# A change to a kernel

A Trainium2 kernel in raw Bass. Each change is traced through the code before it is run; then its result is given, and at the end why.

## The inputs

The reference program's inputs, by name, type and shape:

~~~text
L0_attn_x: float32 [2, 1024, 256]
L0_attn_Wq: float32 [256, 256]
L0_attn_Wk: float32 [256, 256]
L0_attn_Wv: float32 [256, 256]
L0_attn_Wo: float32 [256, 256]
L0_ffn_w_gate_up: float32 [2048, 256]
L0_ffn_w_down: float32 [256, 1024]
L1_attn_Wq: float32 [2048, 256]
L1_attn_Wk: float32 [512, 256]
L1_attn_Wv: float32 [512, 256]
L1_attn_Wo: float32 [256, 2048]
L1_attn_Wkc: float32 [32, 128]
L1_attn_Wgslc: float32 [16, 256]
L1_attn_Wgswa: float32 [16, 256]
L1_ffn_w_gate: float32 [1024, 256]
L1_ffn_w_up: float32 [1024, 256]
L1_ffn_w_down: float32 [256, 1024]
L2_attn_W_in: float32 [256, 4640]
L2_attn_b_in: float32 [4640]
L2_attn_conv_w: float32 [2560, 4]
L2_attn_conv_b: float32 [2560]
L2_attn_A_log: float32 [32]
L2_attn_D_param: float32 [32]
L2_attn_dt_bias: float32 [32]
L2_attn_norm_w: float32 [2048]
L2_attn_W_out: float32 [2048, 256]
L2_attn_b_out: float32 [256]
L2_attn_mup_vector: float32 [4640]
L2_ffn_w1: float32 [704, 256]
L2_ffn_w2: float32 [704, 256]
L2_ffn_w3: float32 [256, 704]
L3_attn_Ws: float32 [256, 32]
L3_attn_Wa: float32 [256, 32]
L3_attn_Wo: float32 [256, 256]
L3_attn_bo: float32 [256]
L3_ffn_router_w: float32 [256, 16]
L3_ffn_W1: float32 [16, 256, 512]
L3_ffn_W2: float32 [16, 512, 256]
~~~

## The kernel

This version passes the check below. Parts that the changes do not touch are left out, as marked.

~~~python
import numpy as np
from contextlib import ExitStack
import concourse.bass as bass
from concourse import mybir
F32 = mybir.dt.float32
U32 = mybir.dt.uint32
I32 = mybir.dt.int32
F32R = mybir.dt.float32r
ALU = mybir.AluOpType
ACT = mybir.ActivationFunctionType
AX = mybir.AxisListType
T = 2048
NT = 16
D = 256
NEG = -1.0e30
X0, XNT0, CONST0, WA0, WF0, WK0, EX0, END = 0, 4096, 8192, 9216, 22224, 28672, 52000, 53200
# ... lines 17 to 19 left out
class Signal:
    def __init__(self, sem, base):
        self.sem, self.base = sem, base
class Waits:
    def __init__(self, engine):
        self.engine, self.had = engine, {}
    def wait_ge(self, signal, n):
        n = n + signal.base if n > 0 else 0
        if n > self.had.get(signal.sem.name, 0):
            self.had[signal.sem.name] = n
            self.engine.wait_ge(signal.sem, n)
class Slots:
    def __init__(self, n):
        self.n, self.at, self.freed = n, -1, [None] * n
    def take(self, name, count):
        self.at = (self.at + 1) % self.n
        before, self.freed[self.at] = self.freed[self.at], (name, count)
        return self.at, before
class Order:
    def __init__(self):
        self.steps, self.count, self.no = [], {}, {}
    def add(self, *step):
        n = self.count.get(step[0], 0)
        self.count[step[0]] = n + 1
        self.no[step] = n
        self.steps.append(step)
class Tally:
    def __init__(self):
        self.n, self.at = 0, {}
    def add(self, *key):
        self.n += 1
        self.at[key] = self.n
class Net:
    def __init__(self, nc, ctx, ins, outs):
# ... lines 54 to 57 left out
        with nc.sbuf_tensor("back", [128, END - R0], F32) as self.back:
            pass
        self.rounded = ctx.enter_context(nc.sbuf_tensor("rounded", [128, END - R0], F32R))
        self.PS = ctx.enter_context(nc.psum_tensor("ps", [128, 8, 512], F32))
# ... lines 62 to 64 left out
        self.X = self.sb(X0, 16, 256)
        self.XNT = self.sb(XNT0, 2, 2048)
        self.ident = self.sb(CONST0, 128)
# ... lines 68 to 73 stand in the diff
            self.sems[name] = self.ctx.enter_context(self.nc.semaphore(name))
            self.made[name] = 0
        base = self.made[name]
        self.made[name] += total
        return Signal(self.sems[name], base)
# ... lines 79 to 91 left out
    def sb(self, at, *shape):
        if at >= R0:
            return self.view(self.back, at - R0, shape)
        return self.view(self.front, at, shape)
class Stage:
    def pe(self, e, w):
        pass
    def act(self, e, w):
        pass
    def dve(self, e, w):
        pass
    def pool(self, e, w):
        pass
    def sp(self, e, w):
        pass
class Barrier(Stage):
    def __init__(self, net):
        self.all = net.flag("all_done", 4)
    def pe(self, e, w):
        e.drain().then_inc(self.all.sem, 1)
        w.wait_ge(self.all, 4)
    def act(self, e, w):
        e.drain().then_inc(self.all.sem, 1)
        w.wait_ge(self.all, 4)
    def dve(self, e, w):
        e.drain().then_inc(self.all.sem, 1)
        w.wait_ge(self.all, 4)
    def pool(self, e, w):
        e.drain().then_inc(self.all.sem, 1)
        w.wait_ge(self.all, 4)
    def sp(self, e, w):
        w.wait_ge(self.all, 4)
class Begin(Stage):
    def __init__(self, net):
        self.net = net
        self.x = [net.flag("x_in%d" % g, 16) for g in range(4)]
        self.blank = net.flag("blank", 2)
        self.const = net.flag("consts", 2)
    def pe(self, e, w):
        w.wait_ge(self.const, 2)
    def act(self, e, w):
        w.wait_ge(self.const, 2)
    def dve(self, e, w):
        w.wait_ge(self.const, 2)
    def pool(self, e, w):
# ... lines 137 to 142 stand in the diff
        e.affine_select(out=k.ident, in_=k.ident, compare_op=ALU.not_equal, fill=1.0, base=0, pattern=[[-1, 128]],
                        channel_multiplier=1).then_inc(self.const.sem, 1)
        e.affine_select(out=k.mask, in_=k.mask, compare_op=ALU.is_ge, fill=NEG, base=0, pattern=[[-1, 128]],
                        channel_multiplier=1).then_inc(self.const.sem, 1)
        w.wait_ge(self.const, 2)
    def sp(self, e, w):
        for g in range(4):
            x = slice(4 * g, 4 * g + 4)
            e.dma_start(self.net.X[:, x, :], self.net.ins["x"][:, x, :]).then_inc(self.x[g].sem, 16)
class Load(Stage):
    def __init__(self, net, name, pairs, more=0):
        self.net, self.pairs = net, pairs
        self.total = 16 * (len(pairs) + more)
        self.arrived = net.flag(name, self.total)
    def sp(self, e, w):
# ... lines 158 to 199 stand in the diff
            e.bn_stats(self.st[:, i, :], X[:, i, :]).then_inc(self.stat.sem, 1)
# ... lines 201 to 234 stand in the diff
        self.m = net.flag("f_mul", 32)
        self.d = net.flag("f_down", 8)
        self.x = net.flag("f_added", 8)
    def pe(self, e, w):
        PS, XNT = self.net.PS, self.net.XNT
        w.wait_ge(self.load.arrived, self.load.total)
        for step in self.order.steps:
            n = self.order.no[step]
            if step[0] == "up":
# ... lines 244 to 246 left out
                for k in range(2):
                    t = e.matmul(PS[:, n % 2, :], self.Wgu[:, k, f * 128:f * 128 + 128], XNT[:, k, tok],
                                 start=(k == 0), stop=(k == 1))
                t.then_inc(self.g.sem, 1)
                w.wait_ge(self.m, n - 1)
                for k in range(2):
# ... lines 253 to 273 stand in the diff
            n = self.order.no[step]
            if step[0] == "up":
                _, tt, f = step
                w.wait_ge(self.s, n + 1)
                w.wait_ge(self.u, n + 1)
# ... lines 279 to 290 stand in the diff
        self.blank = net.flag("z_blank", 1)
        self.done = net.flag("z_done", 2)
    def dve(self, e, w):
        e.memset(self.h.KS.bitcast(F32), 0.0).then_inc(self.blank.sem, 1)
    def pool(self, e, w):
        net, h = self.net, self.h
# ... lines 297 to 302 left out
        e.drain().then_inc(self.done.sem, 1)
# ... lines 304 to 309 left out
class Heads0(Stage):
    def __init__(self, net):
        self.net = net
        sb, sbr = net.sb, net.sbr
# ... lines 314 to 317 left out
        self.Wd = sb(WA0 + 3072, 8, 256)
# ... lines 319 to 327 left out
        at = WK0
# ... lines 329 to 333 left out
        self.work = at + 19200
        self.PT = [sb(at + 19200 + 2048 * i, 4, 512) for i in range(2)]
        self.load = Load(net, "w_attn", [(self.W[0][0], "l0_wq"), (self.W[0][1], "l0_wqs"), (self.W[1][0], "l0_wk"),
                                         (self.W[1][1], "l0_wks"), (self.Wv, "l0_wv"), (self.Wo, "l0_wo"),
                                         (self.Tc, "l0_tc"), (self.Ts, "l0_ts")])
    def plan(self, net, ffn):
        self.ffn = ffn
        order = self.order = Order()
# ... lines 342 to 393 left out
        for step in order.steps:
# ... lines 395 to 449 left out
        i, before = self.slot[key]
# ... lines 451 to 467 left out
    def pe(self, e, w):
        net, PS, XNT, P = self.net, self.net.PS, self.net.XNT, self.products
        w.wait_ge(self.load.arrived, self.load.total)
        w.wait_ge(self.scaled, 2)
        for step in self.order.steps:
# ... lines 473 to 568 left out
    def act(self, e, w):
        PS, A = self.net.PS, self.activations
# ... lines 571 to 573 left out
        for step in self.order.steps:
# ... lines 575 to 620 left out
    def dve(self, e, w):
        D, X = self.results, self.net.X
        w.wait_ge(self.load.arrived, self.load.total)
        for step in self.order.steps:
# ... lines 625 to 687 left out
    def pool(self, e, w):
        G = self.pooled
        for step in self.order.steps:
# ... lines 691 to 721 left out
        for step in self.order.steps:
# ... lines 723 to 728 left out
class Heads1(Stage):
    def __init__(self, net):
        self.net = net
        sb = net.sb
# ... lines 733 to 737 left out
        self.tmp = [sb(EX0 + 512 * i, 512) for i in range(2)]
# ... lines 739 to 744 left out
        work = WK0 + 13568
# ... lines 746 to 749 left out
        self.load = Load(net, "w_attn", [(self.Wk, "l1_wk"), (self.Wv, "l1_wv"), (self.Tc, "l1_tc"), (self.Ts, "l1_ts"),
                                         (self.Wg, "l1_wg"), (self.Wq, "l1_wq")])
        self.late = Load(net, "w_attn_out", [(self.Wo, "l1_wo")])
    def plan(self, net, ffn, Wd):
        self.ffn, self.Wd = ffn, Wd
        order = self.order = Order()
# ... lines 756 to 758 left out
        def beside(G, qt):
# ... lines 760 to 770 left out
        rest, now, end = [], [], None
        for n, (G, qt) in enumerate(units):
            for h in range(4):
# ... lines 774 to 777 left out
                if h == 0:
# ... lines 779 to 781 left out
                    now, rest = now[:cut], now[cut:]
# ... lines 783 to 797 left out
        for step in order.steps:
# ... lines 799 to 857 left out
        before = self.slot[key][1]
# ... lines 859 to 871 left out
    def turned(self, step):
# ... lines 873 to 877 left out
    def pe(self, e, w):
        net, PS, XNT, P = self.net, self.net.PS, self.net.XNT, self.products
        w.wait_ge(self.load.arrived, self.load.total)
        for step in self.order.steps:
# ... lines 882 to 944 left out
    def act(self, e, w):
        PS, A = self.net.PS, self.activations
        for step in self.order.steps:
# ... lines 948 to 980 left out
    def dve(self, e, w):
        X, D = self.net.X, self.results
        for step in self.order.steps:
# ... lines 984 to 1035 left out
    def pool(self, e, w):
        S = self.pooled
        for step in self.order.steps:
            kind = step[0]
            if kind == "proj":
# ... lines 1041 to 1044 left out
                e.tensor_tensor(dst, dst, self.tmp[self.order.no[step] % 2], ALU.add).then_inc(S.sem, 1)
# ... lines 1046 to 1054 left out
    def sp(self, e, w):
        w.wait_ge(self.products, self.pn["score", 55, 3])
        e.dma_start(self.Wd, self.net.ins["l1_wd"]).then_inc(self.ffn.arrived.sem, 16)
class Clear(Stage):
    def __init__(self, net):
        self.net = net
        self.zero = net.sb(CONST0 + 784, 128)
        self.blank = net.flag("clear_blank", 1)
        self.done = net.flag("clear_done", 16)
    def pool(self, e, w):
        e.memset(self.zero, 0.0).then_inc(self.blank.sem, 1)
# ... lines 1066 to 1069 left out
class Mamba(Stage):
    def __init__(self, net):
        self.net = net
        sb, m = net.sb, net.misc
        self.Win = sb(WA0, 2, 4640)
        self.Wout = sb(WA0 + 9280, 16, 256)
# ... lines 1076 to 1081 left out
        self.vec = sb(m, 204)
        v = self.vec
        self.mup, self.bin, self.cw, self.cb, self.Dv, self.nw = (v[:, 0:36], v[:, 36:72], v[:, 72:152], v[:, 152:172],
                                                                  v[:, 172:188], v[:, 188:204])
        self.bm = sb(m + 204, 36)
        self.dv = sb(m + 240, 4, 32)
        self.bout = sb(WK0 + 20000, 256)
        self.BC = sb(WK0, 4, 1024)
        self.BT = sb(WK0 + 4096, 8, 256)
        self.RAW = sb(WK0 + 6144, 2, 1032)
        self.XC = [sb(WA0 + 13376, 2, 1024), sb(WK0 + 8208, 2, 1024)]
        self.sq = [sb(WA0 + 16192 + 512 * i, 512) for i in range(2)]
        self.rs = [sb(EX0 + 1024 + 8 * i, 8) for i in range(2)]
        self.mhalf = sb(EX0 + 1048, 8)
        self.pair = net.sbr(EX0 + 1056, 64)
        self.XD = sb(WK0 + 10256, 8, 256)
        self.LT = sb(WK0 + 12304, 4, 8, 128)
        self.Y = sb(WK0 + 16400, 2, 1024)
        self.CP = sb(WK0 + 18448, 1024)
        self.R = net.sbr(WK0 + 19472, 2048)
        self.Z = [sb(WK0 + 21520 + 512 * i, 512) for i in range(2)]
# ... lines 1103 to 1110 stand in the diff
        self.read = net.flag("b_read", 1)
    def dve(self, e, w):
        m = self.mem
        w.wait_ge(m.load.arrived, m.load.total)
        e.tensor_tensor(m.bm, m.bin, m.mup, ALU.mult)
        e.drain().then_inc(self.read.sem, 1)
    def pool(self, e, w):
        net, m = self.net, self.mem
        for i in range(4):
            e.tensor_copy(m.ident4[:, i * 128:i * 128 + 128], net.ident)
        w.wait_ge(m.load.arrived, m.load.total)
        w.wait_ge(self.read, 1)
        for i in range(NT):
            e.tensor_tensor(net.X[:, i, :], net.X[:, i, :], m.bout, ALU.add)
class MambaSteps(Stage):
    def __init__(self, net, mem):
        self.net, self.m = net, mem
        s = net.flag
        self.mm = s("d_mm", 1)
        self.lin = s("d_lin", 5)
        self.exp = s("d_exp", 2)
        self.chain = s("d_chain", 24)
        self.a_in = s("d_a_in", 1)
        self.a = s("d_a", 1)
        self.turned = s("d_turned", 4)
        self.r = s("d_rows", 4)
        self.prod = s("d_products", 17)
        self.high = s("d_high", 4)
# ... lines 1139 to 1144 stand in the diff
                             start=(k == 0), stop=(k == 1))
        t.then_inc(self.mm.sem, 1)
        w.wait_ge(self.a, 1)
        W1 = net.sb(WK0 + 512, 16, 32)
        for j in range(4):
            w.wait_ge(self.r, j - 1)
            for i in range(4):
                t = e.transpose(net.PS[0:32, 2 + j % 2, i * 128:i * 128 + 128], W1[:, j * 4 + i, :], net.ident)
            t.then_inc(self.turned.sem, 1)
    def act(self, e, w):
        net, m = self.net, self.m
        W1, W2 = net.sb(WK0 + 512, 16, 32), net.sb(WK0 + 1024, 16, 32)
        w.wait_ge(self.lin, 5)
        e.activation(W2, W1, ACT.Exp).then_inc(self.exp.sem, 1)
        e.activation(m.dv[:, 3, :], m.dv[:, 3, :], ACT.Exp).then_inc(self.exp.sem, 1)
        w.wait_ge(self.a_in, 1)
        e.activation(W1, W1, ACT.Exp, scale=-1.0).then_inc(self.a.sem, 1)
        rows = net.sb(WK0 + 12304, 2048)
        w.wait_ge(self.prod, 17)
        for j in range(4):
            o = slice(j * 512, j * 512 + 512)
            e.activation(m.R[0:64, o], rows[0:64, o], ACT.Copy).then_inc(self.high.sem, 1)
    def dve(self, e, w):
        net, m = self.net, self.m
# ... lines 1169 to 1186 left out
        e.reciprocal(W[3], W[3]).then_inc(c.sem, 1)
# ... lines 1188 to 1206 left out
        for j in range(4):
            w.wait_ge(self.turned, j + 1)
            e.tensor_copy(R[0:32, j * 512:j * 512 + 512], net.PS[0:32, 2 + j % 2, :]).then_inc(self.r.sem, 1)
        w.wait_ge(self.r, 4)
        for i in range(16):
# ... lines 1212 to 1217 stand in the diff
            e.tensor_scalar(m.Wout[:, k, :], m.Wout[:, k, :], m.nw[:, k:k + 1], None, ALU.mult)
        w.wait_ge(self.prod, 17)
        for j in range(4):
            o = slice(j * 512, j * 512 + 512)
            w.wait_ge(self.high, j + 1)
            e.tensor_tensor(m.R[64:128, o], R[0:64, o], m.R[0:64, o], ALU.subtract)
    def pool(self, e, w):
        m, ident = self.m, self.net.ident
        e.memset(m.mhalf, -0.5)
        e.tensor_tensor(m.pair, ident[:, 0:64], ident[:, 64:128], ALU.add)
        e.memset(m.RAW[:, :, 0:3], 0.0)
class MambaScan(Stage):
    def __init__(self, net, mem):
        self.net, self.m = net, mem
        order = self.order = Order()
# ... lines 1233 to 1273 left out
        for step in order.steps:
# ... lines 1275 to 1328 left out
    A, B, S, Y = (0, 1), (2, 3, 4), 7, (5, 6)
# ... lines 1330 to 1336 left out
        i, before = self.slot[key]
# ... lines 1338 to 1346 left out
    def pe(self, e, w):
        net, m, P = self.net, self.m, self.products
        ident, XNT = net.ident, net.XNT
        S = net.PS[:, self.S, 0:256].rearrange("p (c d) -> p c d", c=4)
        for step in self.order.steps:
# ... lines 1352 to 1455 left out
    def act(self, e, w):
        net, m, A = self.net, self.m, self.activations
        for step in self.order.steps:
            kind = step[0]
            if kind == "raw":
# ... lines 1461 to 1465 left out
                for tt in range(2):
                    w.wait_ge(self.products, self.pn[step + (tt,)])
                    e.activation(m.RAW[:, i % 2, 3 + tt * 512:3 + tt * 512 + 512], self.bank(step + (tt,), self.A),
                                 ACT.Identity, scale=m.mup[:, tile:tile + 1],
                                 bias=m.bm[:, tile:tile + 1]).then_inc(A.sem, 1)
# ... lines 1471 to 1481 left out
            elif kind == "gate":
# ... lines 1483 to 1487 left out
                e.activation(m.Z[s], self.bank(step, self.A), ACT.Silu, scale=m.mup[:, tile:tile + 1],
                             bias=m.bm[:, tile:tile + 1]).then_inc(A.sem, 1)
# ... lines 1490 to 1499 left out
    def dve(self, e, w):
        net, m, D = self.net, self.m, self.results
        S = net.PS[:, self.S, 0:256].rearrange("p (c d) -> p c d", c=4)
        for step in self.order.steps:
            kind = step[0]
            if kind not in ("raw", "first", "tap", "bt"):
# ... lines 1506 to 1508 left out
                four = slice(c4 * 4, c4 * 4 + 4)
# ... lines 1510 to 1598 left out
        net, m, G = self.net, self.m, self.pooled
        for step in self.order.steps:
# ... lines 1601 to 1639 left out
        for step in self.order.steps:
# ... lines 1641 to 1654 left out
class Quantize(Stage):
    def __init__(self, net, mem, scan):
        self.net, self.m, self.scan = net, mem, scan
        self.XH, self.XL = net.sbr(R0, 2, 2048), net.sbr(R0 + 4096, 2, 2048)
        self.Q12 = net.sbr(R0 + 8192, 2, 1408)
        self.Q3 = net.sbr(R0 + 11008, 6, 256)
        self.st = net.sb(WA0, 8)
        self.w3 = net.flag("w_ffn3", 16)
        self.high = net.flag("q_high", 8)
        self.sum = net.flag("q_sum", 3)
        self.all = net.flag("q_all", 3)
        self.gam = net.flag("q_gamma", 3)
        self.thr = net.flag("q_half", 6)
        self.low = net.flag("q_low", 3)
    def pe(self, e, w):
        for n in range(3):
            w.wait_ge(self.sum, n + 1)
            w.wait_ge(self.gam, n - 1)
            e.matmul(self.net.PS[:, n % 2, 0:1], self.net.ones, self.st[:, n:n + 1], start=True,
                     stop=True).then_inc(self.all.sem, 1)
    def act(self, e, w):
        for i in range(8):
            tt, k = i // 2, i % 2
            tok = slice(tt * 512, tt * 512 + 512)
            e.activation(self.XH[:, k, tok], self.net.XNT[:, k, tok], ACT.Copy).then_inc(self.high.sem, 1)
    def dve(self, e, w):
        net, m, st = self.net, self.m, self.st
        w.wait_ge(self.scan.w12, 16)
# ... lines 1683 to 1698 left out
    def pool(self, e, w):
        for i in range(8):
            tt, k = i // 2, i % 2
            tok = slice(tt * 512, tt * 512 + 512)
            w.wait_ge(self.high, i + 1)
            e.tensor_tensor(self.XL[:, k, tok], self.net.XNT[:, k, tok], self.XH[:, k, tok], ALU.subtract)
# ... lines 1705 to 1723 stand in the diff
        self.d, self.x = s("t_down", 8), s("t_added", 8)
    @staticmethod
    def rows(f):
        return 64 if f == 5 else 128
    def pe(self, e, w):
        PS, q = self.net.PS, self.q
        XP = (q.XH, q.XL)
        for step in self.order.steps:
            n = self.order.no[step]
            if step[0] == "up":
# ... lines 1734 to 1740 left out
                t.then_inc(self.g.sem, 1)
                w.wait_ge(self.m, n - 1)
                for k in range(4):
# ... lines 1744 to 1763 stand in the diff
            w.wait_ge(self.m, n - 2)
            e.activation(self.tmp[n % 3][:r, :], self.net.PS[:r, n % 2, :], ACT.Sigmoid).then_inc(self.s.sem, 1)
            w.wait_ge(self.m, n + 1)
            w.wait_ge(self.d, 2 * (tt - 1))
            e.activation(self.H[tt % 2][:r, 0, f, :], self.prod[n % 3][:r, :], ACT.Copy).then_inc(self.hi.sem, 1)
    def dve(self, e, w):
        X, PS = self.net.X, self.net.PS
        for step in self.order.steps:
            n = self.order.no[step]
            if step[0] == "up":
                r = self.rows(step[2])
                w.wait_ge(self.s, n + 1)
                w.wait_ge(self.u, n + 1)
# ... lines 1777 to 1790 stand in the diff
            w.wait_ge(self.d, 2 * (tt - 1))
            e.tensor_tensor(self.H[tt % 2][:r, 1, f, :], self.prod[n % 3][:r, :], self.H[tt % 2][:r, 0, f, :],
                            ALU.subtract).then_inc(self.lo.sem, 1)
class Memory3:
    def __init__(self, net):
        sb = net.sb
# ... lines 1797 to 1799 left out
        self.bo = sb(P0 + 640, 256)
        self.Wr = sb(P0 + 896, 2, 16)
        self.XN = sb(P0 + 1024, 16, 256)
        self.QT, self.KT = sb(P0 + 5120, 1024), sb(P0 + 6144, 1024)
        self.AW = P0 + 7168
        self.MW = MW = self.AW + 3584
# ... lines 1806 to 1810 left out
        self.load = Load(net, "w_attn", [(self.Wsa, "l3_wsa"), (self.Wo, "l3_wo"), (self.bo, "l3_bo"),
                                         (self.Wr, "l3_wr")])
    def row(self, n, i):
        return bass.IndirectOffsetOnAxis(ap=self.idx[:, n, i:i + 1].bitcast(U32), axis=0)
class LoadExperts(Stage):
    def __init__(self, net, first, last, signal=None):
        self.net, self.first, self.last = net, first, last
        self.arrived = signal or net.flag("w_experts", 32 * 16)
        self.after = None
    def sp(self, e, w):
        if self.after:
            w.wait_ge(*self.after)
        for x in range(self.first, self.last):
            at = EW0 + 2048 * x if x < 14 else XNT0 + 2048 * (x - 14)
            e.dma_start(self.net.sbw(at, 2, 512), self.net.ins["l3_w1"][:, x]).then_inc(self.arrived.sem, 16)
            e.dma_start(self.net.sbw(at + 1024, 4, 256), self.net.ins["l3_w2"][:, x]).then_inc(self.arrived.sem, 16)
# ... lines 1827 to 1841 stand in the diff
        MW, sb = mem.MW, net.sb
        self.tables = [sb(MW + 256 * i, 16, 16) for i in range(6)]
        self.base = sb(MW + 1536, 17, 16)
        self.M8, self.I8 = sb(MW + 1808, 16, 8), sb(MW + 1936, 16, 8)
        self.IF = sb(MW + 2064, 16, 2)
        self.io, self.io128, self.io47 = sb(MW + 2096, 16), sb(MW + 2112, 16), sb(MW + 2128, SLOTS)
# ... lines 1848 to 1869 left out
    def pe(self, e, w):
        net, m = self.net, self.m
        PS = net.PS
        w.wait_ge(m.load.arrived, m.load.total)
# ... lines 1874 to 1878 left out
        for tt in range(4):
# ... lines 1880 to 1888 left out
    def act(self, e, w):
        m, PS = self.m, self.net.PS
        for tt in range(4):
            r = slice(32 * (tt // 2), 32 * (tt // 2) + 32)
            kb = slice((tt % 2) * 512, (tt % 2) * 512 + 512)
            w.wait_ge(self.qk, tt + 1)
            e.activation(m.QT[r, kb], PS[0:32, tt, :], ACT.Copy)
            e.activation(m.KT[r, kb], PS[32:64, tt, :], ACT.Copy,
                         scale=float(np.float32(1.0 / np.sqrt(32)))).then_inc(self.qkd.sem, 1)
        w.wait_ge(self.gap, 1)
        e.activation(m.PR[:, :, 1], m.PR[:, :, 1], ACT.Exp).then_inc(self.gexp.sem, 1)
    def dve(self, e, w):
        net, m, c = self.net, self.m, self.chain
        PS = net.PS
# ... lines 1903 to 1937 left out
        e.tensor_tensor(self.st0, self.inc, self.ne, ALU.subtract).then_inc(c.sem, 1)
# ... lines 1939 to 1948 left out
        e.tensor_reduce(self.fidx[:, 1, :], O2, AX.X, ALU.add).then_inc(self.found.sem, 1)
# ... lines 1950 to 1955 left out
        e.tensor_reduce(self.ft, self.big, AX.X, ALU.add).then_inc(k.sem, 1)
# ... lines 1957 to 1969 left out
        e.reciprocal(m.PR[:, :, 0], m.PR[:, :, 0]).then_inc(k.sem, 1)
        w.wait_ge(k, 8)
        e.tensor_tensor(m.PR[:, :, 1], m.PR[:, :, 1], m.PR[:, :, 0], ALU.mult).then_inc(self.shares.sem, 1)
    def pool(self, e, w):
        m = self.m
        for dst, step, n in ((self.io, 1, 16), (self.io128, 128, 16), (self.io47, 1, SLOTS)):
# ... lines 1976 to 1982 left out
        w.wait_ge(self.clear.done, 16)
        for i in range(NT):
# ... lines 1985 to 1992 stand in the diff
            order.add("score", qt)
            for s in ready:
                order.add(*s)
            ready = [("turn", qt, j) for j in range(min(2, qt + 1))]
# ... lines 1997 to 2021 left out
    def pe(self, e, w):
        net, m, PS = self.net, self.m, self.net.PS
        r = slice(32 * self.b, 32 * self.b + 32)
        w.wait_ge(self.router.qkd, 4)
        for step in self.order.steps:
# ... lines 2027 to 2060 left out
    def act(self, e, w):
        PS = self.net.PS
        for step in self.order.steps:
            kind, qt = step[:2]
            n = self.order.no[step]
            if kind == "score":
# ... lines 2067 to 2069 left out
                if qt > 1:
                    w.wait_ge(self.tu, self.order.no["turn", qt - 2, qt - 2] + 1)
# ... lines 2072 to 2074 left out
            elif kind == "turn" and n % 2 == 0:
                w.wait_ge(self.tu, n + 1)
                w.wait_ge(self.mu, n - 3)
                e.activation(self.PT[n % 4], PS[:, 4 + n % 3, 0:128], ACT.Copy).then_inc(self.eva.sem, 1)
            elif kind == "tail":
                w.wait_ge(self.n2, qt + 1)
                e.activation(self.nb[qt % 2][:, 256:512], PS[:, 7, 0:256], ACT.Copy).then_inc(self.nc.sem, 1)
    def dve(self, e, w):
        net, m, PS, X = self.net, self.m, self.net.PS, self.net.X
        for step in self.order.steps:
# ... lines 2085 to 2087 left out
            if kind == "score":
# ... lines 2089 to 2092 left out
                if qt > 1:
                    w.wait_ge(self.tu, self.order.no["turn", qt - 2, qt - 2] + 1)
                e.tensor_reduce(st[:, 0, 0:1], s[:, :nk], AX.X, ALU.max, negate=True).then_inc(self.mx.sem, 1)
# ... lines 2096 to 2099 left out
            elif kind == "tail":
                nb = self.nb[qt % 2]
                w.wait_ge(self.ex, qt + 1)
                e.reciprocal(st[:, 2, 0:1], st[:, 1, 0:1]).then_inc(self.rc.sem, 1)
                w.wait_ge(self.rc, qt + 1)
                w.wait_ge(self.mu, self.order.no["mul", qt, qt] + 1)
                w.wait_ge(self.nw, qt - 1)
# ... lines 2107 to 2112 stand in the diff
                    w.wait_ge(self.router.shares, 1)
                    w.wait_ge(self.got[qt - 4], 128)
                    w.wait_ge(self.nx, qt + 1)
                    for i in range(4 * qt - 16, 4 * qt - 12):
                        e.scalar_tensor_tensor(X[:, i, :], m.YT[:, 0, i, :], m.PR[:, i, 0:1], X[:, i, :], ALU.mult,
# ... lines 2118 to 2121 left out
    def pool(self, e, w):
        m = self.m
        if self.b == 1:
            for i in range(NT):
                for n in range(2):
                    e.indirect_dma_start(m.YT[:, n, i, :], None, self.net.yg,
                                         m.row(n, i)).then_inc(self.got[i // 4].sem, 16)
class Experts(Stage):
    def __init__(self, net, mem, router, weights):
        self.net, self.m, self.router, self.weights = net, mem, router, weights
        at = mem.MW
# ... lines 2133 to 2140 left out
        self.xp, self.xt, self.up, self.si = s("e_x_turned", SLOTS), s("e_xt", SLOTS), s("e_up", SLOTS), s("e_silu", SLOTS)
        self.hp, self.ht, self.dn, self.yc = s("e_h_turned", SLOTS), s("e_ht", SLOTS), s("e_down", SLOTS), s("e_y", SLOTS)
    def pe(self, e, w):
        net, m, PS = self.net, self.m, self.net.PS
        whole = net.whole
        col = {}
        w.wait_ge(self.router.cols, 1)
        w.wait_ge(self.weights.arrived, 32 * 16)
# ... lines 2149 to 2182 left out
    def act(self, e, w):
        PS = self.net.PS
        for n in range(-1, SLOTS + 1):
# ... lines 2186 to 2191 left out
            if s >= 0:
                w.wait_ge(self.dn, s + 1)
                w.wait_ge(self.out[s % 3], 16 * (s // 3))
                e.activation(self.Yb[s % 3], PS[:, 6 + s % 2, 0:256], ACT.Copy).then_inc(self.yc.sem, 1)
    def dve(self, e, w):
        PS = self.net.PS
        for n in range(-2, SLOTS):
            s = n + 2
            if s < SLOTS:
                w.wait_ge(self.xp, s + 1)
                w.wait_ge(self.up, s - 2)
# ... lines 2203 to 2208 left out
    def sp(self, e, w):
        xg, yg = self.net.xg, self.net.yg
        w.wait_ge(self.router.sent, 32 * 16)
# ... lines 2212 to 2222 left out
class Stored(Stage):
    def __init__(self, net, experts):
        self.x = experts
    def pool(self, e, w):
        for i in range(3):
            w.wait_ge(self.x.out[i], 16 * len(range(i, SLOTS, 3)))
class End(Stage):
    def __init__(self, net):
        self.net = net
        self.out = net.flag("out", 16)
    def sp(self, e, w):
        e.dma_start(self.net.outs["out"], self.net.X).then_inc(self.out.sem, 16)
        w.wait_ge(self.out, 16)
def stages(net):
    start = Begin(net)
    out = [start]
    h = Heads0(net)
    Wgu, Wd = net.sb(WF0, 2, 2048), net.sb(WF0 + 4096, 8, 256)
    f = Load(net, "w_ffn", [(Wgu, "l0_wgu")], 1)
# ... lines 2242 to 2269 stand in the diff
        net = Net(nc, ctx, ins, outs)
        block = ctx.enter_context(nc.Block())
# ... lines 2272 to 2300 left out
def rope(n, d):
    inv = (np.float32(1.0) / np.power(np.float32(10000.0), np.arange(d // 2, dtype=np.float32) / np.float32(d // 2)))
    ang = np.arange(n, dtype=np.float32)[:, None] * inv.astype(np.float32)[None, :]
    return np.cos(ang).T.astype(np.float32), np.sin(ang).T.astype(np.float32)
def layout(i):
# ... lines 2306 to 2308 left out
    turned = (h + np.concatenate([np.arange(8, 16), np.arange(8)])[None]).ravel()
# ... lines 2310 to 2351 left out
def kernel(**inputs):
# ... lines 2353 to 2357 left out
    ins = {k: nc.dram_tensor(k, v.shape, mybir.dt.from_np(v.dtype), kind="ExternalInput").ap()
           for k, v in arrays.items()}
    outs = {"out": nc.dram_tensor("out", (128, 16, 256), F32, kind="ExternalOutput").ap()}
# ... lines 2361 to 2363 left out
~~~

## The check

Each version is built for the chip and then run in the instruction-level simulator with its race detector on. The run must end, and the outputs must be finite and agree with the reference within bounds. A version can fail by a data race, a semaphore race, a deadlock, NaN or inf, wrong values, a read of memory that it has not written, or a refusal by the build. The simulator fills memory that was never written with NaN and refuses most reads of bytes that still belong to an earlier tile.

## Change 1, to the kernel above

~~~diff
--- before.py
+++ after.py
@@ -68,6 +68,7 @@
         self.mask = self.sb(CONST0 + 128, 128)
         self.ones = self.sb(CONST0 + 256, 128)
         self.eps = self.sb(CONST0 + 384, 1)
+        self.mhalf = self.sb(CONST0 + 388, 4)
         self.misc = CONST0 + 400
     def flag(self, name, total):
         if name not in self.sems:
@@ -137,6 +138,7 @@
         k = self.net
         e.memset(k.ones, 1.0)
         e.memset(k.eps, 1e-5)
+        e.memset(k.mhalf, -0.5)
         e.memset(k.ident, 0.0).then_inc(self.blank.sem, 1)
         e.memset(k.mask, 0.0).then_inc(self.blank.sem, 1)
         w.wait_ge(self.blank, 2)
@@ -158,42 +160,43 @@
         for dst, src in self.pairs:
             e.dma_start(dst, self.net.ins[src]).then_inc(self.arrived.sem, 16)
 class Norm(Stage):
-    def __init__(self, net, XN=None, work=WK0, x=None):
-        self.net, self.XN, self.x = net, XN, x
+    def __init__(self, net, XN=None, work=WK0, x=None, inside=False):
+        self.net, self.XN, self.x, self.inside = net, XN, x, inside
         self.st = net.sb(work, 16, 6)
         self.mv = net.sb(work + 96, 16, 2)
         self.sd = net.sb(work + 128, 16)
         self.tmp = [net.sb(work + 256 + 256 * i, 256) for i in range(8)]
         self.stat = net.flag("n_stat", 16)
         self.mean = net.flag("n_mean", 16)
+        self.add = net.flag("n_eps", 4 if inside else 0)
         self.root = net.flag("n_root", 4)
-        self.inv = net.flag("n_inv", 4)
+        self.inv = net.flag("n_inv", 0 if inside else 4)
         self.xn = net.flag("n_xn", 16)
         self.turned = net.flag("n_turned", 16)
         self.out = net.flag("n_out", 4)
     def row(self, i):
         return self.tmp[i % 8] if self.XN is None else self.XN[:, i, :]
-    def pe(self, e, w):
-        for i in range(NT):
+    def banks(self, g):
+        at = 6 if self.inside else 2 * g
+        return self.net.PS[:, at:at + 2, :]
+    def pe_turn(self, e, w, g):
+        if self.inside:
+            w.wait_ge(self.out, g)
+        for i in range(4 * g, 4 * g + 4):
             w.wait_ge(self.xn, i + 1)
             for c in range(2):
-                o = self.net.PS[:, 2 * (i // 4) + c, (i % 4) * 128:(i % 4) * 128 + 128]
-                t = e.transpose(o, self.row(i)[:, c * 128:c * 128 + 128], self.net.ident)
+                t = e.transpose(self.banks(g)[:, c, (i % 4) * 128:(i % 4) * 128 + 128],
+                                self.row(i)[:, c * 128:c * 128 + 128], self.net.ident)
             t.then_inc(self.turned.sem, 1)
     def act_root(self, e, w, g):
         w.wait_ge(self.mean, 4 * g + 4)
         e.activation(self.sd[:, 4 * g:4 * g + 4], self.mv[:, 4 * g:4 * g + 4, 1], ACT.Sqrt,
                      bias=self.net.eps).then_inc(self.root.sem, 1)
-    def act(self, e, w):
-        self.act_root(e, w, 0)
-        for g in range(4):
-            if g < 3:
-                self.act_root(e, w, g + 1)
-            w.wait_ge(self.turned, 4 * g + 4)
-            e.activation(self.net.XNT[:, :, g * 512:g * 512 + 512], self.net.PS[:, 2 * g:2 * g + 2, :],
-                         ACT.Copy).then_inc(self.out.sem, 1)
+    def act_out(self, e, w, g):
+        w.wait_ge(self.turned, 4 * g + 4)
+        e.activation(self.net.XNT[:, :, g * 512:g * 512 + 512], self.banks(g), ACT.Copy).then_inc(self.out.sem, 1)
     def dve_stats(self, e, w, g):
-        X = self.net.X
+        X, four = self.net.X, slice(4 * g, 4 * g + 4)
         if self.x:
             w.wait_ge(self.x[g], 16)
         for i in range(4 * g, 4 * g + 4):
@@ -201,34 +204,57 @@
         for i in range(4 * g, 4 * g + 4):
             w.wait_ge(self.stat, i + 1)
             e.bn_aggr(self.mv[:, i, :], self.st[:, i, :]).then_inc(self.mean.sem, 1)
+        if self.inside:
+            w.wait_ge(self.mean, 4 * g + 4)
+            e.tensor_scalar(self.sd[:, four], self.mv[:, four, 1], 1e-5, None, ALU.add).then_inc(self.add.sem, 1)
+    def dve_rows(self, e, w, g):
+        sd = self.sd[:, 4 * g:4 * g + 4]
+        w.wait_ge(self.root, g + 1)
+        if not self.inside:
+            e.reciprocal(sd, sd).then_inc(self.inv.sem, 1)
+            w.wait_ge(self.inv, g + 1)
+        w.wait_ge(self.mean, 4 * g + 4)
+        for i in range(4 * g, 4 * g + 4):
+            if self.XN is None:
+                w.wait_ge(self.turned, i - 7)
+            e.tensor_scalar(self.row(i), self.net.X[:, i, :], self.mv[:, i, 0:1], self.sd[:, i:i + 1],
+                            ALU.subtract, ALU.mult).then_inc(self.xn.sem, 1)
+    def pool_root(self, e, w, g):
+        sd = self.sd[:, 4 * g:4 * g + 4]
+        w.wait_ge(self.add, g + 1)
+        e.tensor_tensor(sd, sd, self.net.mhalf, ALU.pow).then_inc(self.root.sem, 1)
+    def pe(self, e, w):
+        for g in range(4):
+            self.pe_turn(e, w, g)
+    def act(self, e, w):
+        self.act_root(e, w, 0)
+        for g in range(4):
+            if g < 3:
+                self.act_root(e, w, g + 1)
+            self.act_out(e, w, g)
     def dve(self, e, w):
         self.dve_stats(e, w, 0)
         for g in range(4):
             if g < 3:
                 self.dve_stats(e, w, g + 1)
-            sd = self.sd[:, 4 * g:4 * g + 4]
-            w.wait_ge(self.root, g + 1)
-            e.reciprocal(sd, sd).then_inc(self.inv.sem, 1)
-            w.wait_ge(self.inv, g + 1)
-            w.wait_ge(self.mean, 4 * g + 4)
-            for i in range(4 * g, 4 * g + 4):
-                if self.XN is None:
-                    w.wait_ge(self.turned, i - 7)
-                e.tensor_scalar(self.row(i), self.net.X[:, i, :], self.mv[:, i, 0:1], self.sd[:, i:i + 1],
-                                ALU.subtract, ALU.mult).then_inc(self.xn.sem, 1)
+            self.dve_rows(e, w, g)
 class Ffn(Stage):
-    def __init__(self, net, Wgu, Wd, load, work=WK0):
-        self.net, self.Wgu, self.Wd, self.load = net, Wgu, Wd, load
+    def __init__(self, net, Wgu, Wd, load, norm, work=WK0):
+        self.net, self.Wgu, self.Wd, self.load, self.norm = net, Wgu, Wd, load, norm
         self.tmp = [net.sb(work + 512 * i, 512) for i in range(3)]
         self.H = [net.sb(work + 1536 + 4096 * i, 8, 512) for i in range(2)]
         self.order = Order()
         for tt in range(5):
-            if tt < 4:
-                for f in range(8):
-                    self.order.add("up", tt, f)
-            if tt > 0:
-                for i in (0, 2):
-                    self.order.add("down", tt - 1, i)
+            rest = [[("down", tt - 1, 0), ("down", tt - 1, 2), ("stats", tt - 1)], [("rows", tt - 1)],
+                    [("turn", tt - 1)], [("out", tt - 1)]] if tt else [[]] * 4
+            for f in range(8 if tt < 4 else 0):
+                self.order.add("up", tt, f)
+                if f in (2, 4, 5, 6):
+                    for s in rest.pop(0):
+                        self.order.add(*s)
+            for r in rest:
+                for s in r:
+                    self.order.add(*s)
         self.g = net.flag("f_gate", 32)
         self.u = net.flag("f_up", 32)
         self.s = net.flag("f_silu", 32)
@@ -253,21 +279,27 @@
                     t = e.matmul(PS[:, 2 + n % 2, :], self.Wgu[:, k, 1024 + f * 128:1024 + f * 128 + 128],
                                  XNT[:, k, tok], start=(k == 0), stop=(k == 1))
                 t.then_inc(self.u.sem, 1)
-            else:
+            elif step[0] == "turn":
+                self.norm.pe_turn(e, w, step[1])
+            elif step[0] == "down":
                 _, tt, i = step
                 w.wait_ge(self.m, 8 * tt + 8)
-                w.wait_ge(self.x, n - 3)
+                w.wait_ge(self.x, n - 1)
                 for j in range(2):
                     for k in range(8):
-                        t = e.matmul(PS[:, 4 + n % 4, j * 256:j * 256 + 256],
+                        t = e.matmul(PS[:, 4 + n % 2, j * 256:j * 256 + 256],
                                      self.H[tt % 2][:, k, (i + j) * 128:(i + j) * 128 + 128], self.Wd[:, k, :],
                                      start=(k == 0), stop=(k == 7))
                 t.then_inc(self.d.sem, 1)
     def act(self, e, w):
-        for n in range(32):
-            w.wait_ge(self.g, n + 1)
-            w.wait_ge(self.m, n - 2)
-            e.activation(self.tmp[n % 3], self.net.PS[:, n % 2, :], ACT.Silu).then_inc(self.s.sem, 1)
+        for step in self.order.steps:
+            n = self.order.no[step]
+            if step[0] == "up":
+                w.wait_ge(self.g, n + 1)
+                w.wait_ge(self.m, n - 2)
+                e.activation(self.tmp[n % 3], self.net.PS[:, n % 2, :], ACT.Silu).then_inc(self.s.sem, 1)
+            elif step[0] == "out":
+                self.norm.act_out(e, w, step[1])
     def dve(self, e, w):
         X, PS = self.net.X, self.net.PS
         for step in self.order.steps:
@@ -279,12 +311,20 @@
                 w.wait_ge(self.d, 2 * (tt - 1))
                 e.tensor_tensor(self.H[tt % 2][:, f, :], self.tmp[n % 3], PS[:, 2 + n % 2, :],
                                 ALU.mult).then_inc(self.m.sem, 1)
-            else:
+            elif step[0] == "stats":
+                w.wait_ge(self.x, 2 * step[1] + 2)
+                self.norm.dve_stats(e, w, step[1])
+            elif step[0] == "rows":
+                self.norm.dve_rows(e, w, step[1])
+            elif step[0] == "down":
                 _, tt, i = step
                 x = X[:, tt * 4 + i:tt * 4 + i + 2, :]
                 w.wait_ge(self.d, n + 1)
-                e.tensor_tensor(x, x, PS[:, 4 + n % 4, :].rearrange("p (a b) -> p a b", a=2),
+                e.tensor_tensor(x, x, PS[:, 4 + n % 2, :].rearrange("p (a b) -> p a b", a=2),
                                 ALU.add).then_inc(self.x.sem, 1)
+    def pool(self, e, w):
+        for g in range(4):
+            self.norm.pool_root(e, w, g)
 class Zeros0(Stage):
     def __init__(self, net, heads):
         self.net, self.h = net, heads
@@ -1103,8 +1143,9 @@
         self.Bd = sb(WK0 + 22544, 4, 4, 32)
         self.H = [sb(WK0 + 23056 + 64 * i, 64) for i in range(4)]
         self.ach = sb(m + 368, 8)
-        self.load = Load(net, "w_attn", [(self.Win, "l2_win"), (self.Wout, "l2_wout"), (self.vec, "l2_vec"),
+        self.load = Load(net, "w_attn", [(self.Win, "l2_win"), (self.vec, "l2_vec"),
                                          (self.dv, "l2_dt"), (self.bout, "l2_bout")])
+        self.late = Load(net, "w_attn_out", [(self.Wout, "l2_wout")])
 class MambaBias(Stage):
     def __init__(self, net, mem):
         self.net, self.mem = net, mem
@@ -1139,6 +1180,7 @@
     def pe(self, e, w):
         net, m = self.net, self.m
         p = net.PS[:, 0, :]
+        w.wait_ge(m.load.arrived, m.load.total)
         for i in range(NT):
             for k in range(2):
                 t = e.matmul(p[:, i * 32:i * 32 + 32], net.XNT[:, k, i * 128:i * 128 + 128], m.Win[:, k, 4608:4640],
@@ -1212,6 +1254,7 @@
             o = slice(i * 128, i * 128 + 128)
             e.tensor_tensor_scan(R[32:64, o], R[0:32, o], net.ones[0:32, :], 1.0, ALU.mult,
                                  ALU.mult).then_inc(self.prod.sem, 1)
+        w.wait_ge(m.late.arrived, 16)
         w.wait_ge(self.prod, 16)
         e.memset(R[0:32, 0:2048:128], 0.0).then_inc(self.prod.sem, 1)
         for k in range(16):
@@ -1705,19 +1748,23 @@
     def sp(self, e, w):
         e.dma_start(self.m.W3, self.net.ins["l2_w3"]).then_inc(self.w3.sem, 16)
 class Ternary(Stage):
-    def __init__(self, net, q, work=WA0):
-        self.net, self.q = net, q
+    def __init__(self, net, q, norm, work):
+        self.net, self.q, self.norm = net, q, norm
         self.tmp = [net.sb(work + 512 * i, 512) for i in range(3)]
         self.prod = [net.sb(work + 1536 + 512 * i, 512) for i in range(3)]
         self.H = [net.sbr(R0 + 12544 + 6144 * i, 2, 6, 512) for i in range(2)]
         self.order = Order()
         for tt in range(5):
-            if tt < 4:
-                for f in range(6):
-                    self.order.add("up", tt, f)
-            if tt > 0:
-                for i in (0, 2):
-                    self.order.add("down", tt - 1, i)
+            rest = [[("down", tt - 1, 0), ("down", tt - 1, 2), ("stats", tt - 1)], [("rows", tt - 1)],
+                    [("turn", tt - 1)], [("out", tt - 1)]] if tt else [[]] * 4
+            for f in range(6 if tt < 4 else 0):
+                self.order.add("up", tt, f)
+                if f in (2, 3, 4, 5):
+                    for s in rest.pop(0):
+                        self.order.add(*s)
+            for r in rest:
+                for s in r:
+                    self.order.add(*s)
         s = net.flag
         self.g, self.u, self.s, self.m = s("t_gate", 24), s("t_up", 24), s("t_sig", 24), s("t_mul", 24)
         self.hi, self.lo = s("t_high", 24), s("t_low", 24)
@@ -1744,20 +1791,27 @@
                     t = e.matmul(PS[:r, 2 + n % 2, :], q.Q12[:, k // 2, 704 + f * 128:704 + f * 128 + r],
                                  XP[k % 2][:, k // 2, tok], start=(k == 0), stop=(k == 3))
                 t.then_inc(self.u.sem, 1)
-            else:
+            elif step[0] == "turn":
+                self.norm.pe_turn(e, w, step[1])
+            elif step[0] == "down":
                 _, tt, i = step
                 w.wait_ge(self.hi, 6 * tt + 6)
                 w.wait_ge(self.lo, 6 * tt + 6)
-                w.wait_ge(self.x, n - 3)
+                w.wait_ge(self.x, n - 1)
                 for j in range(2):
                     for k in range(12):
                         r = self.rows(k // 2)
-                        t = e.matmul(PS[:, 4 + n % 4, j * 256:j * 256 + 256],
+                        t = e.matmul(PS[:, 4 + n % 2, j * 256:j * 256 + 256],
                                      self.H[tt % 2][:r, k % 2, k // 2, (i + j) * 128:(i + j) * 128 + 128],
                                      q.Q3[:r, k // 2, :], start=(k == 0), stop=(k == 11))
                 t.then_inc(self.d.sem, 1)
     def act(self, e, w):
-        for n in range(24):
+        for step in self.order.steps:
+            if step[0] == "out":
+                self.norm.act_out(e, w, step[1])
+            if step[0] != "up":
+                continue
+            n = self.order.no[step]
             tt, f = n // 6, n % 6
             r = self.rows(f)
             w.wait_ge(self.g, n + 1)
@@ -1777,14 +1831,24 @@
                 w.wait_ge(self.lo, n - 2)
                 e.tensor_tensor(self.prod[n % 3][:r, :], self.tmp[n % 3][:r, :], PS[:r, 2 + n % 2, :],
                                 ALU.mult).then_inc(self.m.sem, 1)
-            else:
+            elif step[0] == "stats":
+                w.wait_ge(self.x, 2 * step[1] + 2)
+                self.norm.dve_stats(e, w, step[1])
+            elif step[0] == "rows":
+                self.norm.dve_rows(e, w, step[1])
+            elif step[0] == "down":
                 _, tt, i = step
                 x = X[:, tt * 4 + i:tt * 4 + i + 2, :]
                 w.wait_ge(self.d, n + 1)
-                e.tensor_tensor(x, x, PS[:, 4 + n % 4, :].rearrange("p (a b) -> p a b", a=2),
+                e.tensor_tensor(x, x, PS[:, 4 + n % 2, :].rearrange("p (a b) -> p a b", a=2),
                                 ALU.add).then_inc(self.x.sem, 1)
     def pool(self, e, w):
-        for n in range(24):
+        for step in self.order.steps:
+            if step[0] == "stats":
+                self.norm.pool_root(e, w, step[1])
+            if step[0] != "up":
+                continue
+            n = self.order.no[step]
             tt, f = n // 6, n % 6
             r = self.rows(f)
             w.wait_ge(self.hi, n + 1)
@@ -1827,15 +1891,12 @@
 class Bias3(Stage):
     def __init__(self, net, mem):
         self.net, self.m = net, mem
-        self.read = net.flag("b_read", 1)
-    def dve(self, e, w):
-        e.drain().then_inc(self.read.sem, 1)
+        self.added = net.flag("b_added", 16)
     def pool(self, e, w):
         X = self.net.X
         w.wait_ge(self.m.load.arrived, self.m.load.total)
-        w.wait_ge(self.read, 1)
         for i in range(NT):
-            e.tensor_tensor(X[:, i, :], X[:, i, :], self.m.bo, ALU.add)
+            e.tensor_tensor(X[:, i, :], X[:, i, :], self.m.bo, ALU.add).then_inc(self.added.sem, 1)
 class Router(Stage):
     def __init__(self, net, mem, clear):
         self.net, self.m, self.clear = net, mem, clear
@@ -1985,8 +2046,8 @@
             for n in range(2):
                 e.indirect_dma_start(self.net.xg, m.row(n, i), m.XN[:, i, :], None).then_inc(self.sent.sem, 16)
 class Attend3(Stage):
-    def __init__(self, net, mem, router, b):
-        self.net, self.m, self.router, self.b = net, mem, router, b
+    def __init__(self, net, mem, router, b, bias):
+        self.net, self.m, self.router, self.b, self.bias = net, mem, router, b, bias
         order = self.order = Order()
         ready = []
         for qt in range(8):
@@ -2107,6 +2168,7 @@
                 e.tensor_scalar(nb[:, 0:256], PS[:, 7, 0:256], st[:, 2, 0:1], None,
                                 ALU.mult).then_inc(self.nn.sem, 1)
                 x = X[:, self.b * 8 + qt, :]
+                w.wait_ge(self.bias.added, 16)
                 w.wait_ge(self.nw, qt + 1)
                 e.tensor_tensor(x, x, PS[:, 7, 0:256], ALU.add).then_inc(self.nx.sem, 1)
                 if self.b == 1 and qt >= 4:
@@ -2242,28 +2304,32 @@
     out += [h.load, f, Zeros0(net, h), Norm(net, work=h.work, x=start.x), Barrier(net)]
     h.plan(net, f)
     out += [h, Barrier(net)]
-    ffn = Ffn(net, Wgu, h.Wd, f)
+    beside = WK0 + 9728
+    ffn = Ffn(net, Wgu, h.Wd, f, Norm(net, work=beside, inside=True))
     h = Heads1(net)
     out += [h.load, ffn, Barrier(net)]
     clear = Clear(net)
     f = Load(net, "w_ffn", [(Wgu, "l1_wgu")], 1)
-    out += [h.late, f, clear, Norm(net), Barrier(net)]
+    out += [h.late, f, clear]
     h.plan(net, f, Wd)
-    out += [h, Barrier(net), Ffn(net, Wgu, Wd, f), Barrier(net)]
+    out += [h, Barrier(net)]
     m = Mamba(net)
-    out += [m.load, Norm(net), MambaBias(net, m), Barrier(net), MambaSteps(net, m), Barrier(net)]
+    out += [m.load, Ffn(net, Wgu, Wd, f, Norm(net, work=beside, inside=True)), Barrier(net)]
+    out += [m.late, MambaBias(net, m), MambaSteps(net, m), Barrier(net)]
     scan = MambaScan(net, m)
     q = Quantize(net, m, scan)
-    out += [scan, Barrier(net), q, Barrier(net), Ternary(net, q), Barrier(net)]
+    out += [scan, Barrier(net), q, Barrier(net)]
     m = Memory3(net)
     weights = LoadExperts(net, 0, 14)
-    out += [m.load, weights, Norm(net, m.XN, m.AW), Bias3(net, m), Barrier(net)]
+    out += [m.load, Ternary(net, q, Norm(net, m.XN, m.AW, inside=True), m.MW), Barrier(net)]
+    bias = Bias3(net, m)
+    out += [weights, bias]
     router = Router(net, m, clear)
     late = LoadExperts(net, 14, 16, weights.arrived)
     late.after = (router.qk, 4)
     x = Experts(net, m, router, weights)
-    out += [router, late, Attend3(net, m, router, 0), Barrier(net), x, Stored(net, x), Barrier(net),
-            Attend3(net, m, router, 1), Barrier(net), End(net)]
+    out += [router, late, Attend3(net, m, router, 0, bias), Barrier(net), x, Stored(net, x), Barrier(net),
+            Attend3(net, m, router, 1, bias), Barrier(net), End(net)]
     return out
 def build(nc, ins, outs):
     with ExitStack() as ctx:
~~~

### Trace

1. Hunks, in order.
   - `Net` gains `mhalf`, 4 words at `CONST0 + 388`. `Begin.pool` memsets it to -0.5.
   - `Norm` is split into `pe_turn`, `act_out`, `dve_rows` and `pool_root`. An `inside` form uses banks 6 and 7, `n_eps`, and a Pool pow.
   - `Ffn` interleaves stats, rows, turn and out of the next norm. Its down banks shrink from 4..7 to 4, 5.
   - `Mamba` moves `Wout` into `late`. `MambaSteps.pe` waits for the load and `dve` waits for `late`.
   - `Ternary` is interleaved the same way, and its work area is a parameter.
   - `Bias3` drops `read` and counts `added` to 16. `Attend3` waits for 16.
   - `stages` removes standalone norms and several barriers, among them the one between `MambaBias` and `MambaSteps`.

2. Constants. `eps` occupies word 384, `mhalf` 388..391, and `misc` starts at 400, so there is no overlap. `pool_root` reads `sd` [128,4] and `mhalf` [128,4], both SBUF, so no PSUM operand reaches Pool. The memset precedes all uses by at least one `Barrier`, whose Pool side drains.

3. PSUM in `Ffn`. Gate uses `n % 2`, up `2 + n % 2`, down `4 + n % 2`, turns 6 and 7. For down n=0 and 1 the wait `n - 1` is at most 0; n=2 needs `x` 1, the add that read bank 4; n=7 needs 6, whose last add read bank 5. For turns, g=0 waits for nothing, g=1 needs `out` 1, g=3 needs 3. Each reuse is closed by `w.wait_ge(self.out, g)`.

4. Can the interleave in `Ffn` deadlock? At tt=1, PE does ups 8..10, downs 0 and 1, ups 11..13, then turn 0, then up 14. Turn 0 needs `xn` 1..4. DVE issues rows 0 after its up f=4, which needs only PE up 12, already issued before the turn. Rows need `root` 1 from Pool, which needs `n_eps` 1 from stats, placed after the down adds. ACT's `out` 0 follows its up f=6, and PE's up f=6 follows the turn without needing `out`. At tt=4 the lists drain in the order downs, stats, rows, turn, out. No cycle appears.

5. Does `act_out` overwrite `XNT` tokens that PE still reads? Group 0 is written after `turned` 4, incremented by transposes issued after all ups of tile 0. The Trainium skill says matmuls complete in program order on TensorE, so those ups are finished. Group 3 comes after the last ups likewise.

6. Norm data. Stats of tile 0 wait for `x` 2, both down adds. `tensor_scalar` waits for all four means before reading `mv`. `pool_root` waits for `n_eps` g+1 and rows wait for `root` g+1. Row buffer i=8 reuses slot 0 and waits for `turned` 1, so the transpose has read it. For `inside`, `n_inv` has total 0 and is neither waited for nor incremented, so bases stay consistent; `n_eps` gets 4 and receives 4.

7. Space beside `Ffn`. Its work ends at `WK0` + 1536 + 8192 = 9728, exactly `beside`; the norm ends at 9728 + 256 + 2048 = 12032. `bout`, arriving meanwhile, is at `WK0 + 20000`. `Win` spans 9216..18496 and `Wgu` starts at 22224. `Wout` spans 18496..22592 and would hit `Wgu`, which explains `late`; that load follows the barrier. The `Wout` multiply is covered by `w.wait_ge(m.late.arrived, 16)`.

8. `Ternary`. The steps mirror `Ffn`, with "up" at f=2, 3, 4, 5. At tt=1 Pool does lows 6..8, then root 0, then low 9. Low 8 needs `hi` 9, which ACT reaches without any norm result. DVE rows 0 after up 9 need that root, and up 9 waits for `lo` 7, earlier on Pool. PE turn 0 after up 10 needs only those rows. `P0` and `R0` are left out, so the placement of `XN`, `AW` and `MW` against the quantized weights cannot be summed.

9. `Bias3` beside `Attend3`. Pool adds `bo` into all 16 X tiles, one increment each. The printed attention add does `w.wait_ge(self.bias.added, 16)` before touching X. The norm's reads of X precede a barrier. That removed ordering is replaced.

10. `MambaBias` beside `MambaSteps` now runs with no barrier between. Reads of X by the norm are finished at the barrier after `Ffn`. PE's new load wait covers `Win`. The remaining question is which memory Pool still uses while `MambaSteps` runs. Pool executes sixteen `e.tensor_tensor(net.X[:, i, :], net.X[:, i, :], m.bout, ALU.add)`, and `m.bout` is `sb(WK0 + 20000, 256)`, words 48672..48927.

11. `MambaSteps.act` writes `m.R`, which is `net.sbr(WK0 + 19472, 2048)`, words 48144..50191. `bout` is therefore columns 528..783 of `R`, inside the j=1 chunk 512..1023. Are `sb` and `sbr` really the same bytes there? `back` is allocated in a `with` that closes at once, and `rounded`, of the same size, is allocated immediately after, so the two share addresses. `sb` maps addresses at or above `R0` to `back`. `Ternary.H` ends at `R0 + 12544 + 12288`, which must fit below `END` 53200, so `R0` is at most 28368 and 48672 lies in `back`. The views alias.

12. Does anything order Pool's reads before ACT's write `e.activation(m.R[0:64, o], rows[0:64, o], ACT.Copy)` at j=1? ACT waits for `prod` 17, incremented by DVE. DVE's route is the load, `read`, the chain, ACT's exps and PE's transposes. `read` goes from DVE to Pool, the wrong direction. The sixteen adds carry no increment. `MambaSteps.pool` performs memsets and one add, also with no increment, and its full body is printed. No semaphore can carry Pool's progress to ACT or DVE before the next `Barrier`, so left-out lines in `dve` cannot supply the edge.

13. DVE has the same conflict: `e.tensor_tensor(m.R[64:128, o], ...)` at j=1 overwrites the other half of `bout` after `high` 2, itself an ACT increment. In the removed sequence the barrier stood exactly between these reads and writes. In time Pool may finish first, because the DVE chain is long, so values could come out right; the pair is still unordered.

14. Weighing. The new scheduling inside the feed-forward stages is closed by its waits, and the bias in layer 3 received a counter. Layer 2 received none: Pool's reads of `m.bout` and the ACT and DVE writes of `m.R` are unordered on every schedule. The forecast is that the race detector reports a write to `R` against Pool's read of `bout`. Lesser doubts are the unseen layout of `P0` and the unseen placement of `ident4`.

Verdict before the run: it fails with a data race (chance of passing: 7 in 100).

### Result

The version failed with a data race.

~~~text
RaceCondition: Single-core race (core 0)
WRITE(rounded) without proper synchronization with prior op READ(back) which is Pool instruction #502, but this WRITE is only synchronized with Pool instructions through #482.
Prior Instruction I-24904 :  PL TensorTensor out=[dt.float32@front_set+3840:[[28368, 128], [1, 256]]] in=[dt.float32@front_set+3840:[[28368, 128], [1, 256]], dt.float32@back_set+20304:[[24832, 128], [1, 256]]] op=AluOpType.add 
Current Instruction I-15734 : ACT Activation out=[dt.float32r@rounded_set+20288:[[24832, 64], [1, 512]]] in=[dt.float32@back_set+13120:[[24832, 64], [1, 512]], 0, 1, 0] func=ActivationFunctionType.Copy  update:S[d_high]++1
~~~

## Why change 1 failed

Another version passed the same check. Against the failing version:

~~~diff
--- before.py
+++ after.py
@@ -1125,7 +1125,7 @@
                                                                   v[:, 172:188], v[:, 188:204])
         self.bm = sb(m + 204, 36)
         self.dv = sb(m + 240, 4, 32)
-        self.bout = sb(WK0 + 20000, 256)
+        self.bout = sb(WK0 + 21520, 256)
         self.BC = sb(WK0, 4, 1024)
         self.BT = sb(WK0 + 4096, 8, 256)
         self.RAW = sb(WK0 + 6144, 2, 1032)
~~~

The new `stages` puts `MambaBias` and `MambaSteps` side by side: `out += [m.late, MambaBias(net, m), MambaSteps(net, m), Barrier(net)]`. Before, a `Barrier` stood between them.

`MambaBias.pool` reads `m.bout` sixteen times. `bout` starts at 28672 + 20000 = 48672. `R` starts at 28672 + 19472 = 48144 and has 2048 words, so it covers `bout`. The message gives `back` 20304 for the read. With R0 = 48672 - 20304 = 28368, the j=1 chunk of `R` starts at 48144 + 512 - 28368 = 20288, the printed write, and covers 20288..20799. `back` and `rounded` share bytes.

The write follows DVE's `prod` 17. No signal runs from Pool's adds to ACT before the next `Barrier`, since neither they nor the instructions of `MambaSteps.pool` carry an increment. So ACT knows Pool only through #482, and the last add (X words 3840, tile 15) is #502.

The rule comes from the message and the Trainium skill's architecture page: engines run in parallel and synchronize only through semaphores.

The repair's `self.bout = sb(WK0 + 21520, 256)` starts where `R` ends (19472 + 2048 = 21520). It overlaps `Z[0]`, which the scan writes after the next `Barrier`. This cures the fault.

A chip could be harmed too: a slow Pool would add overwritten bias words. Whether it would in practice is not run.

The trace in hindsight. Step 12 decided it, on the overlap computed in step 11: 528..783 of `R`, inside the j=1 chunk, which the message's 20304 and 20288 confirm. Step 11 derived R0 at most 28368; the message shows exactly 28368. Step 11 also treated `sb` and `sbr` views as the same bytes with the body of `sbr` left out; the message, which pairs `rounded` with `back`, confirms it. Step 13's second pair, DVE's subtract into `m.R[64:128, o]`, is the same fault on the other half, and the moved `bout` removes it too. The doubts of step 14, the layout at `P0` and the place of `ident4`, are settled for the simulator by the pass of the repaired version. Step 13's guess that Pool finishes first stays not run on a chip.

To carry over. When a barrier between two stages is removed, list the buffers one engine only reads in the first stage and check whether another engine's outputs in the second stage cover those addresses. Reads with no increment on them, and none on anything after them on their engine before the write, leave a later writer on another engine nothing to wait on.
